# A change to a kernel

A Trainium2 kernel in Tile for eight cores. Each change is traced through the code before it is run; then its result is given, and at the end why.

## The inputs

From the reference program:

~~~python
kernel_name = 'mk_conv_preact_d1_conv_nchw128_79d41f'
_drawn_inputs = setup_float32
def setup_float32(seed: int = 0):
    np.random.seed(seed)
    _w = jnp.asarray
    def _rec_inputs():
        import jax
        import jax.numpy as jnp
        _gk = jax.random.key(0)
        x = -8.268e-05 + 0.9999 * jax.random.normal(jax.random.fold_in(_gk, 1), (8, 128, 224, 224), jnp.float32)
        return x
    x = _rec_inputs()
    def _L0_conv_setup():
        import jax, jax.numpy as jnp
        import numpy as np
        WS = 7
        NUM_HEADS = 4
        key = jax.random.key(0)
        k1, k2, k3 = jax.random.split(key, 3)
        B, C, H, W = (8, 128, 224, 224)
        x = jax.random.normal(k1, (B, C, H, W), dtype=jnp.float32)
        w_qkv = jax.random.normal(k2, (3 * C, C), dtype=jnp.float32) * C ** (-0.5)
        w_proj = jax.random.normal(k3, (C, C), dtype=jnp.float32) * C ** (-0.5)
        return {'x': x, 'w_qkv': w_qkv, 'w_proj': w_proj}
    _L0_conv_all = _L0_conv_setup()
    _L0_conv_in = {k: v for k, v in _L0_conv_all.items() if k in ('w_qkv', 'w_proj', )}
    del _L0_conv_all
    return {
        "x": x,
        "L0_conv_w_qkv": _L0_conv_in["w_qkv"],
        "L0_conv_w_proj": _L0_conv_in["w_proj"],
    }
def setup_float32(seed=0):
    import zlib
    import numpy as np
    out = dict(_drawn_inputs(seed))
    spreads = {}
    factors = {}
    for name, (base, spread) in spreads.items():
        noise = np.random.default_rng([zlib.crc32(name.encode()), seed]).standard_normal(out[name].shape)
        drawn = base * np.exp(spread * noise) if base else spread * noise
        out[name] = jnp.asarray(drawn.astype(out[name].dtype))
    for name, factor in factors.items():
        out[name] = (out[name] * factor).astype(out[name].dtype)
    return out
def setup_inputs():
    return {k: jnp.asarray(v).astype(jnp.bfloat16) for k, v in setup_float32(0).items()}
~~~

## The kernel

This version passes the check below.

~~~python
import concourse.tile as tile
from concourse import mybir
from concourse.libnrt import PhysicalAddress, logical_to_physical_core_id
from concourse.kernels.custom_comms.operand import get_peer_info
from concourse.masks import make_identity
BF = mybir.dt.bfloat16
F32 = mybir.dt.float32
AF = mybir.ActivationFunctionType
ALU = mybir.AluOpType
AX = mybir.AxisListType
ET = mybir.EngineType
N_CORES = 8
WS = 7
NT = WS * WS
HEADS = 4
SCALE = 32.0 ** -0.5
EPS = 1e-5
LIFT = 2.0 ** 20
SAFE = 1e17
ARMS = 256
NSTG = 3
NX = 7
LOOK = 4
def input_shard_spec():
    return {"x": (None, None, ("core_a", "core_b", "hbm"), None)}
def kernel(tc, ins, outs):
    nc = tc.nc
    out = outs[0]
    x = ins["x"]
    w_qkv = ins["L0_conv_w_qkv"]
    w_proj = ins["L0_conv_w_proj"]
    B, C, HL, W = x.shape
    RPI = HL // WS
    WPR = W // WS
    TOK = WS * W
    UT = TOK // 2
    QT = TOK // 4
    UPI = 2 * RPI
    NU = B * UPI
    groups = [list(range(N_CORES))]
    pid = nc.sync.partition_id()
    nc.scalar.preload_act_table_set("natural_log_exp_and_others")
    with (
        tc.sbuf_pool(name="const", bufs=1) as cp,
        tc.sbuf_pool(name="xs", bufs=NX) as xp,
        tc.sbuf_pool(name="stat", bufs=2) as stp,
        tc.sbuf_pool(name="w2", bufs=2) as w2,
        tc.sbuf_pool(name="w1", bufs=1) as w1,
        tc.sbuf_pool(name="w4", bufs=4) as w4,
        tc.psum_pool(name="pg", bufs=4) as psG,
    ):
        def load_x(b, after=None, pieces=1, t=None, which=None):
            if t is None:
                t = xp.tile([128, HL * W], BF, name="xs")
            xv = x[b].rearrange("c h w -> c (h w)")
            n = HL * W // pieces
            for i in range(pieces) if which is None else which:
                d = nc.sync.dma_start(out=t[:, i * n:(i + 1) * n], in_=xv[:, i * n:(i + 1) * n])
                if after is not None:
                    tc.add_manual_dep(d.ins, after.ins.name, mybir.DependencyInfo(mybir.DependencyClass.Sync, mybir.DependencyReason.DATA), reason="the statistics exchange goes first")
            return t
        strips = {0: load_x(0, pieces=4)}
        wraw = cp.tile([128, 4, 128], BF, name="wraw")
        nc.sync.dma_start(out=wraw[:, 0:3, :], in_=w_qkv[:, :].rearrange("(t o) c -> o t c", t=3))
        nc.sync.dma_start(out=wraw[:, 3, :], in_=w_proj[:, :])
        if B > 1:
            strips[1] = load_x(1, pieces=2, which=[0])
        ident = cp.tile([128, 128], BF, name="ident")
        make_identity(nc, ident[:])
        negid = cp.tile([128, 128], BF, name="negid")
        nc.gpsimd.tensor_scalar(out=negid[:], in0=ident[:], scalar1=-1.0, scalar2=None, op0=ALU.mult)
        gg = cp.tile([128, 128], F32, name="gg")
        nc.gpsimd.memset(gg[:], 1.0 / 32.0)
        gv = gg[:].rearrange("p (g c) -> p g c", c=4)
        nc.gpsimd.affine_select(out=gv, in_=gv, pattern=[[-4, 32], [0, 4]], compare_op=ALU.is_ge, fill=0.0, base=0, channel_multiplier=1)
        nc.gpsimd.affine_select(out=gv, in_=gv, pattern=[[4, 32], [0, 4]], compare_op=ALU.is_ge, fill=0.0, base=3, channel_multiplier=-1)
        ones = cp.tile([128, 1], F32, name="ones")
        nc.gpsimd.memset(ones[:], 1.0)
        epst = cp.tile([128, 1], F32, name="epst")
        nc.vector.memset(epst[:], EPS)
        wT = cp.tile([128, 4, 128], BF, name="wT")
        wps = psG.tile([128, 2, 512], F32, name="g")[:, 0, :]
        for i in range(4):
            nc.tensor.matmul(wps[:, i * 128:(i + 1) * 128], lhsT=wraw[:, i, :], rhs=ident[:], start=True, stop=True)
        nc.scalar.activation(wT[:, 0:3, :].rearrange("p a b -> p (a b)"), wps[:, 0:384], AF.Copy)
        nc.scalar.activation(wT[:, 3, :], wps[:, 384:512], AF.Copy, scale=1.0 / LIFT)
        xhs = [cp.tile([128, WPR // 2, 64], BF, name=f"xh{i}") for i in range(LOOK + 1)]
        kss = [cp.tile([128, UT + 16], BF, name=f"ks{i}") for i in range(2)]
        for padded in xhs:
            nc.gpsimd.memset(padded[:, :, NT:64], 0.0)
        for padded in kss:
            nc.gpsimd.memset(padded[:, UT:UT + 16], 0.0)
        stg = [cp.tile([128, N_CORES - 1, TOK], BF, name=f"stg{i}") for i in range(NSTG)]
        everys = [cp.tile([128, N_CORES, 2], F32, name=f"every{b}") for b in range(B)]
        allf = cp.tile([128, N_CORES, 2], F32, name="allf")
        affine = {}
        bsts = {}
        NBN = 14
        BW = HL * W // NBN
        def stats_part(b, i0, i1):
            if b >= B:
                return
            if b not in bsts:
                bst = stp.tile([128, NBN, 6], F32, name="bst")
                bsts[b] = bst
            for i in range(i0, i1):
                nc.vector.bn_stats(bsts[b][:, i, :], strips[b][:, i * BW:(i + 1) * BW])
        def moments(mv):
            s2 = stp.tile([128, 2], F32, name="s2")
            nc.vector.tensor_copy(s2[:, 0:1], mv[:, 0:1])
            nc.vector.scalar_tensor_tensor(out=s2[:, 1:2], in0=mv[:, 0:1], scalar=mv[:, 0:1], in1=mv[:, 1:2], op0=ALU.mult, op1=ALU.add)
            return s2
        def stats_first():
            t = strips[0]
            n = HL * W
            w = n // 16
            on_act = ((4, 8), (12, 13))
            on_dve = (0, 1, 2, 3, 8, 9, 10, 11, 13, 14, 15)
            share = len(on_dve) / 16
            bst = stp.tile([128, len(on_dve), 6], F32, name="bst0")
            for k, q in enumerate(on_dve):
                nc.vector.bn_stats(bst[:, k, :], t[:, q * w:(q + 1) * w])
            junk = w2.tile([128, HEADS, QT], BF, name="e")[:].rearrange("p h c -> p (h c)")
            acc = stp.tile([128, 2, 2], F32, name="acc0")
            for k, (lo, hi) in enumerate(on_act):
                m = (hi - lo) * w
                nc.scalar.activation(junk[:, 0:m], t[:, lo * w:hi * w], AF.Copy, scale=1.0 / n, accum_out=acc[:, k, 0:1])
                nc.scalar.activation(junk[:, 0:m], t[:, lo * w:hi * w], AF.Square, scale=n ** -0.5, accum_out=acc[:, k, 1:2])
            both = stp.tile([128, 2], F32, name="both")
            nc.vector.tensor_tensor(out=both[:], in0=acc[:, 0, :], in1=acc[:, 1, :], op=ALU.add)
            mv = stp.tile([128, 2], F32, name="mv")
            nc.vector.bn_aggr(mv[:], bst[:])
            s2 = moments(mv)
            nc.vector.scalar_tensor_tensor(out=s2[:], in0=s2[:], scalar=share, in1=both[:], op0=ALU.mult, op1=ALU.add)
            bsts[0] = s2
        def stats_moments(b):
            mv = stp.tile([128, 2], F32, name="mv")
            nc.vector.bn_aggr(mv[:], bsts[b][:])
            bsts[b] = moments(mv)
        def stats_send(b):
            every = everys[b]
            inc = cc.remote_dma_broadcast_einops(every[:], bsts[b][:], remote_sem=cc.sems[b], repeat="R p f -> S p R f")
            cc.wait_inc(cc.sems[b], inc, acquire=[every[:]])
            return cc.last_trigger
        def stats_groups(b, spare=None):
            if b >= B:
                return
            if spare is None:
                spare = psG.tile([128, 2, 512], F32, name="g")
            gp = spare[:, 1, 0:2 * N_CORES]
            nc.tensor.matmul(gp, lhsT=gg[:], rhs=everys[b][:].rearrange("p r f -> p (r f)"), start=True, stop=True)
            bsts[b] = gp
        def stats_sums(b):
            if b >= B:
                return
            tot = cp.tile([128, 2], F32, name=f"tot{b}")
            nc.vector.tensor_reduce(out=tot[:], in_=bsts[b].rearrange("p (r f) -> p f r", f=2), op=ALU.add, axis=AX.X)
            var = stp.tile([128, 1], F32, name="var")
            nc.vector.scalar_tensor_tensor(out=var[:], in0=tot[:, 0:1], scalar=tot[:, 0:1], in1=tot[:, 1:2], op0=ALU.mult, op1=ALU.subtract)
            nc.vector.tensor_scalar(out=var[:], in0=var[:], scalar1=0.0, scalar2=None, op0=ALU.min)
            bsts[b] = tot, var
        def stats_rstd(b):
            if b >= B:
                return
            tot, var = bsts[b]
            rstd = cp.tile([128, 1], F32, name=f"rstd{b}")
            lnv = stp.tile([128, 1], F32, name="lnv")
            nc.scalar.activation(lnv[:], var[:], AF.Ln, bias=epst[:], scale=-1.0)
            bsts[b] = tot, rstd, lnv
        def stats_exp(b):
            if b >= B:
                return
            tot, rstd, lnv = bsts[b]
            nc.scalar.activation(rstd[:], lnv[:], AF.Exp, scale=-0.5)
            affine[b] = tot, rstd
        def stats_bias(b):
            if b >= B:
                return
            tot, rstd = affine[b]
            bias = cp.tile([128, 1], F32, name=f"bias{b}")
            nc.vector.scalar_tensor_tensor(out=bias[:], in0=tot[:, 0:1], scalar=-1.0, in1=rstd[:], op0=ALU.mult, op1=ALU.mult)
            affine[b] = rstd, bias
        def stats_step(t):
            for m, i0, i1 in parts.get(t, ()):
                stats_part(m, i0, i1)
                if i1 == NBN:
                    stats_moments(m)
        def keep_warm(n):
            spare = psG.tile([128, 2, 512], F32, name="g")
            for _ in range(n):
                nc.tensor.matmul(spare[:, 0, :], lhsT=ident[:], rhs=strips[0][:, 0:512], start=True, stop=True)
        U = {}
        def where(t):
            b, q = divmod(t, UPI)
            r, u = divmod(q, 2)
            return b, r, u
        def unit_view(ap, r, u):
            return ap[:, r * TOK:(r + 1) * TOK].rearrange("p (i w j) -> p w i j", i=WS, j=WS)[:, u * (WPR // 2):(u + 1) * (WPR // 2), :, :]
        def norm(t, eng):
            if t >= NU:
                return
            b, r, u = where(t)
            rstd, bias = affine[b]
            xh = xhs[t % (LOOK + 1)]
            eng.tensor_scalar(out=xh[:, :, 0:NT].rearrange("p w (i j) -> p w i j", j=WS), in0=unit_view(strips[b], r, u), scalar1=rstd[:], scalar2=bias[:], op0=ALU.mult, op1=ALU.add)
            U[t] = {"xh": xh}
        def qk_tile(t, which):
            d = U[t]
            nm = ("qs", "ks")[which]
            tl = kss[t % 2] if which else w2.tile([128, UT], BF, name=nm)
            d[nm] = tl
            g = psG.tile([128, 2, 512], F32, name="g")
            for q in range(2):
                nc.tensor.matmul(g[:, q, 0:QT], lhsT=wT[:, which, :], rhs=d["xh"][:, 8 * q:8 * q + 8, 0:NT], start=True, stop=True)
            return tl[:, 0:UT].rearrange("p (a b) -> p a b", a=2), g[:, :, 0:QT]
        def v_tile(t):
            d = U[t]
            d["vt"] = w4.tile([128, 8, 128], BF, name="vt")
            g = psG.tile([128, 2, 512], F32, name="g")
            for q in range(2):
                for p in range(4):
                    w0 = (q * 4 + p) * 2
                    nc.tensor.matmul(g[:, q, p * 128:(p + 1) * 128], lhsT=d["xh"][:, w0:w0 + 2, :].rearrange("p w n -> p (w n)"), rhs=wT[:, 2, :], start=True, stop=True)
            return d["vt"][:].rearrange("p (q a) b -> p q (a b)", q=2), g[:]
        def ev_both(pair, split):
            o, i = (a.rearrange("p a b -> p (a b)") for a in pair)
            one = ev_act((o[:, 0:split], i[:, 0:split]))
            if split == 1024:
                return
            two = ev_dve((o[:, split:], i[:, split:]))
            tc.declare_no_dep(two.ins, one.ins, reason="the two halves of a tile")
        flags = cp.tile([128, 2, NU], F32, name="flags")
        def ev_act(pair):
            return nc.scalar.activation(pair[0], pair[1], AF.Copy)
        def ev_dve(pair):
            return nc.vector.tensor_copy(pair[0], pair[1])
        def scores(t, hp, exact=False):
            d = U[t]
            S = psG.tile([128, 2, 512], F32, name="g")
            for p in range(8):
                for j in range(2):
                    w0 = (p * 2 + j) * NT
                    for hh in range(2):
                        h = 2 * hp + hh
                        nc.tensor.matmul(S[64 * j:64 * j + 64, hh, p * NT:(p + 1) * NT], lhsT=d["ks"][32 * h:32 * h + 32, w0:w0 + 64], rhs=d["qs"][32 * h:32 * h + 32, w0:w0 + NT], start=(p == 0 or not exact), stop=not exact, skip_group_check=exact)
            d["S%d" % hp] = S
        def shift_by_max(t):
            d = U[t]
            m2 = w2.tile([128, 2, QT], BF, name="o")
            for hp in range(2):
                nc.vector.tensor_reduce(out=m2[:, hp, :], in_=d["S%d" % hp][:, :, 0:QT].rearrange("p h c -> p c h"), op=ALU.max, axis=AX.X)
            mx = w1.tile([128, QT], BF, name="rr")
            nc.vector.tensor_tensor(out=mx[:], in0=m2[:, 0, :], in1=m2[:, 1, :], op=ALU.max)
            for hp in range(2):
                for hh in range(2):
                    nc.tensor.matmul(d["S%d" % hp][:, hh, 0:QT], lhsT=negid[:], rhs=mx[:], start=False, stop=True, skip_group_check=True)
        def exp(t, hp):
            d = U[t]
            if hp == 0:
                d["e"] = w2.tile([128, HEADS, QT], BF, name="e")
            nc.scalar.activation(d["e"][:, 2 * hp:2 * hp + 2, :], d["S%d" % hp][:, :, 0:QT], AF.Exp, scale=SCALE)
        def dsum(t):
            d = U[t]
            D = psG.tile([128, 2, 512], F32, name="g")
            for h in range(HEADS):
                nc.tensor.matmul(D[:, 0, 0:QT], lhsT=ident[:], rhs=d["e"][:, h, :], start=(h == 0), stop=(h == HEADS - 1))
            d["D"] = D
        def recip(t, check=True):
            d = U[t]
            ld = w1.tile([128, QT], F32, name="ld")
            nc.scalar.activation(ld[:], d["D"][:, 0, 0:QT], AF.Ln, scale=1.0 / LIFT)
            rr = w1.tile([128, QT], BF, name="rr")
            nc.scalar.activation(rr[:], ld[:], AF.Exp, scale=-1.0, **(dict(accum_out=flags[:, 0, t:t + 1]) if check else {}))
            if check:
                junk = w1.tile([128, QT], BF, name="junk")
                nc.vector.tensor_scalar(out=junk[:], in0=rr[:], scalar1=1.0, scalar2=None, op0=ALU.mult, op1=ALU.min, accum_out=flags[:, 1, t:t + 1])
            d["rr"] = rr
            d["ld"] = ld
        def amul(t):
            d = U[t]
            a = w2.tile([128, HEADS, QT], BF, name="a")
            nc.vector.tensor_tensor(out=a[:], in0=d["e"][:], in1=d["rr"][:, None, :].to_broadcast([128, HEADS, QT]), op=ALU.mult)
            d["a"] = a
        def av(t):
            d = U[t]
            g = psG.tile([128, 2, 512], F32, name="g")
            for p in range(8):
                for h in range(HEADS):
                    for j in range(2):
                        nc.tensor.matmul(g[32 * h:32 * h + 32, j, p * NT:(p + 1) * NT], lhsT=d["vt"][64 * j:64 * j + NT, p, 32 * h:32 * h + 32], rhs=d["a"][64 * j:64 * j + NT, h, p * NT:(p + 1) * NT], start=True, stop=True, tile_position=(64 * j, 32 * h))
            d["av"] = g
        def oevac(t):
            d = U[t]
            o = w2.tile([128, 2, QT], BF, name="o")
            nc.scalar.activation(o[:], d["av"][:, :, 0:QT], AF.Copy)
            d["o"] = o
        def outp(t):
            b, r, u = where(t)
            d = U[t]
            g = psG.tile([128, 2, 512], F32, name="g")
            for j in range(2):
                nc.tensor.matmul(g[:, j, 0:QT], lhsT=wT[:, 3, :], rhs=d["o"][:, j, :], start=True, stop=True)
            d["pp"] = g
        def outadd(t):
            b, r, u = where(t)
            g = U[t]["pp"]
            for j in range(2):
                xv = unit_view(strips[b], r, u)[:, j::2, :, :]
                nc.vector.tensor_tensor(out=xv, in0=g[:, j, 0:QT].rearrange("p (w i j) -> p w i j", i=WS, j=WS), in1=xv, op=ALU.add)
        def peers(arm):
            rk = arm.logical % N_CORES
            base = arm.logical - rk
            return rk, [PhysicalAddress.from_phys(logical_to_physical_core_id(base + q, arm.node_id_4), node_id=arm.node_id_4) for q in range(N_CORES)]
        def mine_of(i):
            b, r = divmod(i, RPI)
            return strips[b][:, r * TOK:(r + 1) * TOK]
        halves = ((0, 3), (3, N_CORES - 1))
        token = cp.tile([1, 2, 2 * NSTG], F32, name="token")
        def store(i, gated=False):
            b, r = divmod(i, RPI)
            nc.sync.dma_start(out=out[b, :, r * WS:(r + 1) * WS, :].rearrange("c i w -> c (i w)"), in_=mine_of(i))
            for h, (lo, hi) in enumerate(halves):
                if gated:
                    k = 2 * (i % NSTG) + h
                    nc.sync.dma_start(out=token[:, 1, k:k + 1], in_=token[:, 0, k:k + 1])
                nc.sync.dma_start(
                    out=out[b].rearrange("c (k h) w -> c k (h w)", k=N_CORES)[:, 1 + lo:1 + hi, r * TOK:(r + 1) * TOK],
                    in_=stg[i % NSTG][:, lo:hi, :],
                )
        def ship(i):
            mine = mine_of(i)
            st = stg[i % NSTG]
            recv = cc.sems[B + 1 + i % NSTG]
            go = cc.sems[B + 1 + NSTG + i % NSTG]
            for arm in tc.SwitchCoreId([ET.Pool, ET.SP], n=ARMS):
                rk, at = peers(arm)
                me = arm.pa
                if rk == 0:
                    inc = sum(get_peer_info(at[q], me).peer_dma_mask.bit_count() for q in range(1, N_CORES))
                    gated = 0 < i <= B * RPI - NSTG
                    if gated:
                        release(i - 1, arm.pa, at, 2 * (i % NSTG))
                    cc.wait_inc(recv, inc, acquire=[st[:]])
                    store(i, gated)
                else:
                    if i >= NSTG:
                        cc.wait_inc(go, 1, acquire_for_writing=[], block_collective=True)
                    z = at[0]
                    cc.remote_dma(st[:, rk - 1, :], mine, remote_sem=recv, pid=z.pnc, routing_id=z.rid, dma_engine_mask=get_peer_info(me, z).peer_dma_mask)
        def release(i, me, at, k):
            st = stg[i % NSTG]
            go = cc.sems[B + 1 + NSTG + i % NSTG]
            done = cc.sems[B + 1 + 2 * NSTG]
            for h, (lo, hi) in enumerate(halves):
                for q in range(1 + lo, 1 + hi):
                    mask = get_peer_info(me, at[q]).peer_dma_mask
                    cc.remote_sem_update(go, pid=at[q].pnc, routing_id=at[q].rid, dma_engine_mask=mask & -mask, release=[st[:, lo:hi, :]], local_sem=done)
                nc.gpsimd.memset(token[:, 0, k + h:k + h + 1], 1.0)
        def settle():
            done = cc.sems[B + 1 + 2 * NSTG]
            for arm in tc.SwitchCoreId([ET.Pool], n=ARMS):
                if arm.logical % N_CORES == 0:
                    cc.wait_inc(done, (B * RPI - NSTG) * (N_CORES - 1), block_collective=True)
        def ship_alone(i):
            b, r = divmod(i, RPI)
            mine = mine_of(i)
            st = stg[i % NSTG]
            with tc.collective(replica_groups=groups, shared_outs=[st[:]], sems=1, alternate_barrier_sems=True) as cc:
                (recv,) = cc.sems
                for arm in tc.SwitchCoreId([ET.Pool], n=ARMS):
                    rk, at = peers(arm)
                    me = arm.pa
                    if rk == 0:
                        inc = sum(get_peer_info(at[q], me).peer_dma_mask.bit_count() for q in range(1, N_CORES))
                        cc.wait_entry_barrier(synchronizes=[st[:]])
                        cc.wait_inc(recv, inc, acquire=[st[:]])
                    else:
                        z = at[0]
                        cc.remote_dma(st[:, rk - 1, :], mine, remote_sem=recv, pid=z.pnc, routing_id=z.rid, dma_engine_mask=get_peer_info(me, z).peer_dma_mask)
            with tc.If(pid == 0):
                store(i)
        def flags_local():
            worst = stp.tile([128, 2], F32, name="worst")
            nc.vector.tensor_reduce(out=worst[:, 0:1], in_=flags[:, 0, :], op=ALU.max, axis=AX.X)
            nc.vector.tensor_reduce(out=worst[:, 1:2], in_=flags[:, 1, :], op=ALU.min, axis=AX.X)
            fine = stp.tile([128, 2], F32, name="fine")
            nc.vector.tensor_scalar(out=fine[:, 0:1], in0=worst[:, 0:1], scalar1=SAFE, scalar2=None, op0=ALU.is_le)
            nc.vector.tensor_scalar(out=fine[:, 1:2], in0=worst[:, 1:2], scalar1=1.0 / SAFE, scalar2=None, op0=ALU.is_ge)
            return fine
        def flags_send(fine):
            inc = cc.remote_dma_broadcast_einops(allf[:], fine[:], remote_sem=cc.sems[B], repeat="R p f -> S p R f")
            cc.wait_inc(cc.sems[B], inc, acquire=[allf[:]])
        def flags_count(allf):
            low = stp.tile([128, 1], F32, name="low")
            nc.vector.tensor_reduce(out=low[:], in_=allf[:].rearrange("p r f -> p (r f)"), op=ALU.min, axis=AX.X)
            cnt = psG.tile([128, 2, 512], F32, name="g")
            nc.tensor.matmul(cnt[0:1, 0, 0:1], lhsT=ones[:], rhs=low[:], start=True, stop=True)
            good = stp.tile([1, 1], mybir.dt.int32, name="good")
            nc.vector.tensor_copy(good[:], cnt[0:1, 0, 0:1])
            _, vals = nc.values_load_multi_w_load_instructions(good[0:1, 0:1], min_val=0, max_val=128, skip_runtime_bounds_check_because="a count of 128 partitions")
            return vals[0]
        parts = {}
        def plan(m, first, counts):
            i = 0
            for k, n in enumerate(counts):
                if n and m < B:
                    parts.setdefault(first + k, []).append((m, i, i + n))
                i += n
        plan(1, 0, (4, 4, 3))
        parts = {t: [(m, i0 + 3, i1 + 3) for m, i0, i1 in v] for t, v in parts.items()}
        for m in range(2, B):
            plan(m, 3 + 7 * (m - 2), (2,) * 7 if m > 2 else (3, 3, 2, 2, 2, 2))
        with tc.collective(replica_groups=groups, shared_outs=[t[:] for t in everys + stg + [allf]], sems=B + 2 + 2 * NSTG) as cc, tc.manual_schedule():
            stats_first()
            trig = stats_send(0)
            if B > 1:
                load_x(1, after=trig, pieces=2, t=strips[1], which=[1])
            for b in range(2, min(B, NX)):
                strips[b] = load_x(b, after=trig)
            keep_warm(6)
            stats_groups(0)
            stats_sums(0)
            stats_rstd(0)
            stats_exp(0)
            stats_bias(0)
            keep_warm(7)
            norm(0, nc.vector)
            for t in range(1, LOOK):
                norm(t, nc.gpsimd)
            ev_act(qk_tile(0, 0))
            ke = qk_tile(0, 1)
            one = ev_dve((ke[0][:, 0, :], ke[1][:, 0, :]))
            two = ev_act((ke[0][:, 1, :], ke[1][:, 1, :]))
            tc.declare_no_dep(two.ins, one.ins, reason="the two halves of a tile")
            keep_warm(2)
            scores(0, 0)
            scores(0, 1)
            stats_part(1, 0, 3)
            exp(0, 0)
            qe = qk_tile(1, 0)
            exp(0, 1)
            ev_act(qe)
            ev_dve(qk_tile(1, 1))
            vz = v_tile(0)
            dsum(0)
            ev_both(vz, 512)
            recip(0)
            ev_both(v_tile(1), 512)
            amul(0)
            for t in range(NU + 2):
                b, q8 = divmod(t, UPI)
                cur = t < NU
                pre = t + 2 < NU
                pv = 0 <= t - 1 < NU
                pp = 0 <= t - 2 < NU
                if q8 == 6 and cur and b > 0 and b + NX - 1 < B:
                    strips[b + NX - 1] = load_x(b + NX - 1)
                if cur and t > 0:
                    exp(t, 0)
                    exp(t, 1)
                if pv and t > 1:
                    amul(t - 1)
                if q8 == 4 and cur:
                    stats_bias(b + 1)
                if t == NU:
                    fine = flags_local()
                if pre:
                    ev_both(v_tile(t + 2), 1024 if t % 2 == 0 and t in parts else 512)
                    ev_act(qk_tile(t + 2, 0))
                if t > 2:
                    stats_step(t)
                if pp:
                    outp(t - 2)
                    outadd(t - 2)
                if pv:
                    av(t - 1)
                    oevac(t - 1)
                if cur and t > 0:
                    dsum(t)
                    if q8 == 3:
                        stats_groups(b + 1, U[t]["D"])
                        stats_sums(b + 1)
                if pre:
                    ev_dve(qk_tile(t + 2, 1))
                if t <= 2:
                    stats_step(t)
                if q8 == 3 and cur:
                    stats_rstd(b + 1)
                if cur and t > 0:
                    recip(t)
                if q8 == 3 and cur:
                    stats_exp(b + 1)
                if t + 1 < NU:
                    scores(t + 1, 0)
                    scores(t + 1, 1)
                for n in range(max(U) + 1, min(t + LOOK + 1, NU)):
                    if n // UPI in affine:
                        norm(n, nc.gpsimd)
                for m, i0, i1 in parts.get(t, ()):
                    if i1 == NBN:
                        stats_send(m)
                if t == NU:
                    flags_send(fine)
                if t >= 2 and (t - 2) % 2 == 1:
                    ship((t - 2) // 2)
            settle()
        good = flags_count(allf)
        with tc.If(good < 128):
            for t in range(NU):
                if t % UPI == 0:
                    strips[t // UPI] = load_x(t // UPI)
                norm(t, nc.vector)
                ev_act(qk_tile(t, 0))
                ev_dve(qk_tile(t, 1))
                ev_act(v_tile(t))
                for hp in range(2):
                    scores(t, hp, exact=True)
                shift_by_max(t)
                for hp in range(2):
                    exp(t, hp)
                dsum(t)
                recip(t, check=False)
                amul(t)
                av(t)
                oevac(t)
                outp(t)
                outadd(t)
                if t % 2 == 1:
                    ship_alone(t // 2)
~~~

## The check

Each version is built for the chip and then run in the instruction-level simulator with its race detector on. The run must end, and the outputs must be finite and agree with the reference within bounds. A version can fail by a data race, a semaphore race, a deadlock, NaN or inf, wrong values, a read of memory that it has not written, or a refusal by the build. The simulator fills memory that was never written with NaN and refuses most reads of bytes that still belong to an earlier tile. Tile gives a tile its slot at its first write; tiles of one tag take their slots in the order in which the code first writes them, while other ready work may be reordered; a deadlock over slots is found when the kernel is built.

## Change 1, to the kernel above

~~~diff
--- before.py
+++ after.py
@@ -16,7 +16,6 @@
 SCALE = 32.0 ** -0.5
 EPS = 1e-5
 LIFT = 2.0 ** 20
-SAFE = 1e17
 ARMS = 256
 NSTG = 3
 NX = 7
@@ -67,6 +66,8 @@
             strips[1] = load_x(1, pieces=2, which=[0])
         ident = cp.tile([128, 128], BF, name="ident")
         make_identity(nc, ident[:])
+        quarter = cp.tile([128, 128], BF, name="quarter")
+        nc.gpsimd.tensor_scalar(out=quarter[:], in0=ident[:], scalar1=0.25, scalar2=None, op0=ALU.mult)
         negid = cp.tile([128, 128], BF, name="negid")
         nc.gpsimd.tensor_scalar(out=negid[:], in0=ident[:], scalar1=-1.0, scalar2=None, op0=ALU.mult)
         gg = cp.tile([128, 128], F32, name="gg")
@@ -229,7 +230,7 @@
                 return
             two = ev_dve((o[:, split:], i[:, split:]))
             tc.declare_no_dep(two.ins, one.ins, reason="the two halves of a tile")
-        flags = cp.tile([128, 2, NU], F32, name="flags")
+        flags = cp.tile([128, NU], F32, name="flags")
         def ev_act(pair):
             return nc.scalar.activation(pair[0], pair[1], AF.Copy)
         def ev_dve(pair):
@@ -263,19 +264,15 @@
             d = U[t]
             D = psG.tile([128, 2, 512], F32, name="g")
             for h in range(HEADS):
-                nc.tensor.matmul(D[:, 0, 0:QT], lhsT=ident[:], rhs=d["e"][:, h, :], start=(h == 0), stop=(h == HEADS - 1))
+                nc.tensor.matmul(D[:, 0, 0:QT], lhsT=quarter[:], rhs=d["e"][:, h, :], start=(h == 0), stop=(h == HEADS - 1))
             d["D"] = D
-        def recip(t, check=True):
+        def recip(t):
             d = U[t]
             ld = w1.tile([128, QT], F32, name="ld")
-            nc.scalar.activation(ld[:], d["D"][:, 0, 0:QT], AF.Ln, scale=1.0 / LIFT)
-            rr = w1.tile([128, QT], BF, name="rr")
-            nc.scalar.activation(rr[:], ld[:], AF.Exp, scale=-1.0, **(dict(accum_out=flags[:, 0, t:t + 1]) if check else {}))
-            if check:
-                junk = w1.tile([128, QT], BF, name="junk")
-                nc.vector.tensor_scalar(out=junk[:], in0=rr[:], scalar1=1.0, scalar2=None, op0=ALU.mult, op1=ALU.min, accum_out=flags[:, 1, t:t + 1])
+            nc.scalar.activation(ld[:], d["D"][:, 0, 0:QT], AF.Ln, scale=4.0 / LIFT)
+            rr = w2.tile([128, QT], BF, name="rr")
+            nc.scalar.activation(rr[:], ld[:], AF.Exp, scale=-1.0)
             d["rr"] = rr
-            d["ld"] = ld
         def amul(t):
             d = U[t]
             a = w2.tile([128, HEADS, QT], BF, name="a")
@@ -289,10 +286,10 @@
                     for j in range(2):
                         nc.tensor.matmul(g[32 * h:32 * h + 32, j, p * NT:(p + 1) * NT], lhsT=d["vt"][64 * j:64 * j + NT, p, 32 * h:32 * h + 32], rhs=d["a"][64 * j:64 * j + NT, h, p * NT:(p + 1) * NT], start=True, stop=True, tile_position=(64 * j, 32 * h))
             d["av"] = g
-        def oevac(t):
+        def oevac(t, check=True):
             d = U[t]
             o = w2.tile([128, 2, QT], BF, name="o")
-            nc.scalar.activation(o[:], d["av"][:, :, 0:QT], AF.Copy)
+            nc.scalar.activation(o[:], d["av"][:, :, 0:QT], AF.Copy, **(dict(accum_out=flags[:, t:t + 1]) if check else {}))
             d["o"] = o
         def outp(t):
             b, r, u = where(t)
@@ -380,12 +377,10 @@
             with tc.If(pid == 0):
                 store(i)
         def flags_local():
-            worst = stp.tile([128, 2], F32, name="worst")
-            nc.vector.tensor_reduce(out=worst[:, 0:1], in_=flags[:, 0, :], op=ALU.max, axis=AX.X)
-            nc.vector.tensor_reduce(out=worst[:, 1:2], in_=flags[:, 1, :], op=ALU.min, axis=AX.X)
+            finite = stp.tile([128, NU], F32, name="finite")
+            nc.vector.tensor_scalar(out=finite[:], in0=flags[:], scalar1=0.0, scalar2=0.0, op0=ALU.mult, op1=ALU.is_equal)
             fine = stp.tile([128, 2], F32, name="fine")
-            nc.vector.tensor_scalar(out=fine[:, 0:1], in0=worst[:, 0:1], scalar1=SAFE, scalar2=None, op0=ALU.is_le)
-            nc.vector.tensor_scalar(out=fine[:, 1:2], in0=worst[:, 1:2], scalar1=1.0 / SAFE, scalar2=None, op0=ALU.is_ge)
+            nc.vector.tensor_reduce(out=fine[:], in_=finite[:].rearrange("p (a b) -> p a b", a=2), op=ALU.min, axis=AX.X)
             return fine
         def flags_send(fine):
             inc = cc.remote_dma_broadcast_einops(allf[:], fine[:], remote_sem=cc.sems[B], repeat="R p f -> S p R f")
@@ -409,7 +404,10 @@
         plan(1, 0, (4, 4, 3))
         parts = {t: [(m, i0 + 3, i1 + 3) for m, i0, i1 in v] for t, v in parts.items()}
         for m in range(2, B):
-            plan(m, 3 + 7 * (m - 2), (2,) * 7 if m > 2 else (3, 3, 2, 2, 2, 2))
+            if m == 2:
+                plan(m, 3, (3, 3, 2, 2, 2, 2))
+            else:
+                plan(m, 9 + 8 * (m - 3), (2, 2, 2, 2, 2, 2, 1, 1))
         with tc.collective(replica_groups=groups, shared_outs=[t[:] for t in everys + stg + [allf]], sems=B + 2 + 2 * NSTG) as cc, tc.manual_schedule():
             stats_first()
             trig = stats_send(0)
@@ -465,7 +463,7 @@
                 if t == NU:
                     fine = flags_local()
                 if pre:
-                    ev_both(v_tile(t + 2), 1024 if t % 2 == 0 and t in parts else 512)
+                    ev_both(v_tile(t + 2), 512)
                     ev_act(qk_tile(t + 2, 0))
                 if t > 2:
                     stats_step(t)
@@ -519,10 +517,10 @@
                 for hp in range(2):
                     exp(t, hp)
                 dsum(t)
-                recip(t, check=False)
+                recip(t)
                 amul(t)
                 av(t)
-                oevac(t)
+                oevac(t, check=False)
                 outp(t)
                 outadd(t)
                 if t % 2 == 1:
~~~

### Trace

1. Hunks in order.
 - `SAFE` goes.
 - New const tile `quarter` [128,128] BF, written by GpSimd from `ident`.
 - `flags` shrinks from [128,2,NU] to [128,NU].
 - `dsum` uses `quarter` as lhsT.
 - `recip` loses `check`, `junk`, `accum_out` and `d["ld"]`; Ln scale becomes `4.0 / LIFT`; `rr` moves from pool w1 to w2.
 - `oevac` gains `check` and `accum_out=flags[:, t:t + 1]`.
 - `flags_local` builds `finite` [128,NU] and reduces it to `fine` [128,2].
 - The `plan` for m > 2 changes its start and counts.
 - The v_tile split becomes always 512.
 - The slow path passes `check=False` to `oevac` instead of `recip`.

2. Sizes. The 224 rows over 8 cores give HL = 28, so RPI = 4, WPR = 32, TOK = 1568, UT = 784, QT = 392, UPI = 8, and with B = 8, NU = 64. NBN = 14 and BW = 448.

3. `SAFE`: is a use left? Its only uses were the two `is_le`/`is_ge` lines, which are removed. Closed.

4. `quarter`: who writes it before `dsum(0)`? `nc.gpsimd.tensor_scalar(out=quarter[:], in0=ident[:], scalar1=0.25, ...)` writes all 128x128 after `make_identity`, SBUF to SBUF, with no PSUM operand. 0.25 is exact in bf16. D now holds a quarter of the sum and Ln takes `4.0 / LIFT` times it, so the value is the former sum/LIFT. That closes the arithmetic.

5. `rr` in w2, two slots. `recip(t)` writes slot t%2 and `amul(t)` reads it in trip t+1 before `recip(t+1)` runs. `shift_by_max` still takes `mx` from w1 under tag "rr", now its only user there. The pools differ, so no slot is shared. `ld` is read by the following Exp in the same function; `d["ld"]` has no other reader in the printed code. No slot cycle appears.

6. Space, in bytes per partition. const: wraw 1024, ident/negid/quarter 768, gg 512, wT 1024, xhs 5x2048 = 10240, kss 3200, stg 3x21952 = 65856, everys 512, flags 256, small tiles about 1000: about 84400. xs: 7x12544 = 87808. w2: 2x(1568+3136+1568+3136+784) = 20384. w1: about 2352. w4: 8192. stat: about 2400. The total is about 205500, against 208 KiB = 212992 that the Trainium skill's SBUF page gives as usable. About 7 KiB remain.

7. `plan`. m = 2: t = 3..8, counts sum to 14. m = 3: t = 9..16, 2x6+1+1 = 14. m = 7: t = 41..48. Does the exchange still come before its use? `stats_groups(b + 1, ...)` for m = 3 is at b = 2, q8 = 3, so t = 19; the send is at t = 16. For m = 7 the send is at t = 48 and the use at t = 51. For m = 2 the send is at 8 and the use at 11. `strips[7]` is loaded at t = 14 (b = 1, q8 = 6), before t = 41. The `bst` tag has two slots and statistics of one image end a trip before the next begin. Every condition holds.

8. `ev_both(..., 512)`: 1024 columns cut into two halves, PSUM bank 0 to ScalarE and bank 1 to VectorE, as `g[:, 0, :]` and `g[:, 1, :]`. `declare_no_dep` covers disjoint halves in different banks, so no bank is shared. Closed.

9. `oevac` operands. Input is `d["av"][:, :, 0:QT]`: `av` writes 4 heads x 32 partitions, j = 0,1 and p*49 for p = 0..7, that is all of 128x2x392. The accumulator output is a [128,1] fp32 SBUF column; the Trainium skill's ScalarE tables page says the accumulator adds the fp32 results along the free dim and works with PSUM operands. Legal.

10. `flags` columns: who writes each before `flags_local` reads them? Formerly `recip(t)` wrote column t in trip t under `if cur and t > 0` (and column 0 in the prologue). All 64 columns were written by the end of trip 63. Now `oevac(t - 1)` writes column t-1 in trip t under `if pv`. Trip 1 writes column 0; trip 30 writes column 29; trip 63 writes column 62; trip 64 writes column 63.

11. Where in trip 64 does the read sit? The body has, in order: `amul(t - 1)`; then `if t == NU: fine = flags_local()`; then the `pre` block (false at 64); then `outp(62)`, `outadd(62)`; then `if pv: av(t - 1); oevac(t - 1)`, which is `oevac(63)`. So `flags_local()` is traced before the instruction that writes `flags[:, 63:64]`.

12. Could the scheduler put the write first? The block is under `tc.manual_schedule()`, and dependencies follow the traced order: the later `oevac(63)` is a write after a read of `flags`, so it is ordered behind the VectorE read. Does something else fill column 63? `flags = cp.tile([128, NU], F32, name="flags")` has no memset, and the only `accum_out` into it is in `oevac`. The const pool has bufs=1 and the name is used once, so no earlier tile supplies the bytes.

13. What happens at the read? `nc.vector.tensor_scalar(out=finite[:], in0=flags[:], ...)` covers all 64 columns, so on all 128 partitions the last fp32 is memory never written, which the simulator holds as NaN. If the value went through, NaN*0 compared with 0 would give 0, `fine[:, 1:2]` would be 0, and `good < 128` would send every core into the slow path. The outputs might then come out right, but the unwritten read itself stands on every schedule and counts as a failure by the stated check.

14. Remaining places. `finite[:].rearrange("p (a b) -> p a b", a=2)` is [128,2,32], reduced over X to [128,2], matching `fine`. `allf` and its wait are unchanged. In the slow path, `recip(t)` and `oevac(t, check=False)` match the new signatures. The semaphore counts in `ship` and `settle` are untouched.

15. Weighing. Spaces, plan, semaphores and operands close. The one fault is column 63 of `flags`, read in trip 64 ahead of `oevac(63)`, certain on every schedule. The forecast is a read of never-written memory; the lesser alternatives are that it is reported as NaN on the way, or that the slow path masks it.

Verdict before the run: it reads memory that it has not written, or goes out of bounds (chance of passing: 7 in 100).

### Result

The version read memory that it had not written, or went out of bounds.

~~~text
concourse.bass_interp.WorkerFailure: Worker process crashed during simulation: 1 (exit code 1), 2 (exit code 1), 3 (exit code 1), 4 (exit code 1), 5 (exit code 1), 6 (exit code 1), 7 (exit code 1), 8 (exit code 1)
Worker 1 raised RuntimeError: Attempt to read data for sbuf tensor flags_179 (id: 35) accessed memory that's partially uninitialized
(The other workers' errors are in this exception's `raised`, and on stderr.)
~~~

## Trying a fix

Step 11 found this fault: the message's `flags_179` (id 35) is the tile `flags`, and its "partially uninitialized" part is column 63, which `oevac(63)` fills only after `flags_local()` in trip 64. All 8 workers crashed on it. The read has to follow that write.

~~~diff
--- before.py
+++ after.py
@@ -461,6 +461,4 @@
                 if q8 == 4 and cur:
                     stats_bias(b + 1)
-                if t == NU:
-                    fine = flags_local()
                 if pre:
                     ev_both(v_tile(t + 2), 512)
@@ -474,4 +472,6 @@
                     av(t - 1)
                     oevac(t - 1)
+                if t == NU:
+                    fine = flags_local()
                 if cur and t > 0:
                     dsum(t)
~~~

Trips 1 to 64 now write columns 0 to 63 before the read, and `fine` still exists before `flags_send(fine)` in that trip. VectorE waits for `oevac(63)`, which needs `amul(63)`, already ahead of it, so no cycle arises. No tile, count or byte is added. What remains is a fault the crash hid, such as the accumulator over a three-dimensional operand or a race in the last ships; both look unlikely. Chance of passing: 88 in 100.

The patched version passed the check.

The pass confirms that reading `flags` after `oevac(63)` ends the refusal, and that no further fault the check can see was hidden behind it. The message prints the refused read for worker 1 alone; that the other seven stopped on the same read is inferred from the code, which has no branch by core around `flags_local()`. The patched version was not run on a chip. The patch cures the order and keeps the whole change, at no cost in order beyond the true dependency: the VectorE work left in trip 65, `outadd(63)`, needs `oevac(63)` anyway. The printed code shows no other place to mend.

## Why change 1 failed

The rule, from the check's statement and the printed message: the bytes of a tile must be written before an instruction such as this VectorE `tensor_scalar` reads them, and the simulator refuses its read of bytes never written.

Before the change `recip(t)` filled column t within trip t (column 0 in the prologue), so an early `flags_local()` in trip 64 was safe. The writer moved one trip later and the reader stayed.

On a chip, leftover bytes would stand for unit 63. A finite leftover passes `is_equal` after `* 0.0`, so an overflow in that unit goes unseen; a non-finite one sends every core into the slow path. Wrong outputs on the given inputs are not shown (not run).

The trace in hindsight. The forecast was right. Steps 10, 11 and 12 decided it and hold.

Step 5 slips for t = 0: `amul(0)` stands in the prologue, not in trip 1, and is still ahead of `recip(1)`. The recount of the plan agrees: m = 7 runs t = 41..48 for use at t = 51. Step 6 rests on rounded small tiles ("about 1000", "about 2400"); the 7 KiB left covers them.

The result settles that the read is refused as such, so the slow-path masking of step 13 was not reached. The patched version's pass settles, for the build and simulator, the doubts over space, the `rr` slots, `quarter` and the new `plan`, which it keeps.

To carry over. When a check's recorded value moves to a later stage of a software-pipelined loop, list for the last trip which column each stage writes, and confirm that the summary reading all columns is issued after the final write.
